# Edge-conditioned message passing followed by normalised relational graph convolution layers

A Trainium2 kernel in raw Bass, and a series of changes to it. Each change is traced through the code, then its result is given.

The kernel ranks edges into tiles of 128 records, scatters the records to DRAM, and then runs three message layers and three relation layers over `NG` groups of `GT` = 8 tiles. In each group the vector engine builds one-hot selectors, the tensor engine gathers node rows through them into PSUM and adds the resulting messages up with further one-hot matrices, and the scalar engine applies the activation or copies. The sync engine streams rows and records into four slots of `row_in` and `rec_in`, while gpsimd builds constants, issues the scatters and accumulates the relation sums. Many working buffers are carved from one SBUF arena that successive phases reuse. Semaphores order the engines: many start at `PRE` = 4, and a wait for group n asks for `done(n)` = n + 5, so waits for slots not yet used are already met.

## The inputs

The reference program's inputs, by name, type and shape:

~~~text
x: float32 [3125, 64]
src: int32 [100000]
dst: int32 [100000]
edge_attr_16: float32 [100000, 16]
edge_type_4: int32 [100000]
L0_gnn_W1e: float32 [144, 64]
L0_gnn_b1e: float32 [64]
L0_gnn_W2e: float32 [64, 64]
L0_gnn_b2e: float32 [64]
L0_gnn_W1n: float32 [128, 64]
L0_gnn_b1n: float32 [64]
L0_gnn_W2n: float32 [64, 64]
L0_gnn_b2n: float32 [64]
L1_gnn_W0: float32 [4, 64, 64]
L1_gnn_root0: float32 [64, 64]
L1_gnn_b0: float32 [64]
L1_gnn_W1: float32 [4, 64, 64]
L1_gnn_root1: float32 [64, 64]
L1_gnn_b1: float32 [64]
L1_gnn_W2: float32 [4, 64, 64]
L1_gnn_root2: float32 [64, 64]
L1_gnn_b2: float32 [64]
~~~

## The kernel

This version passes the check below. Parts that the changes do not touch are left out, as marked.

~~~python
from contextlib import ExitStack
import concourse.bass as bass
from concourse import mybir
ALU = mybir.AluOpType
ACT = mybir.ActivationFunctionType
X_AXIS = mybir.AxisListType.X
F32 = mybir.dt.float32
BF16 = mybir.dt.bfloat16
I32 = mybir.dt.int32
U32 = mybir.dt.uint32
I16 = mybir.dt.int16
P = 128
HID = 64
EPS = 1e-5
GT = 8
REC = HID + 4
SRCLOC, PLACE, TYPE, PT = HID, HID + 1, HID + 2, HID + 3
PER_BANK = 512 // REC
SPAN = 2
K3 = 3 * HID
ROWW = 2 * K3
def gnn_kernel(nc, x, src, dst, edge_attr, edge_type, W1e, b1e, W2e, b2e, W1n, b1n, W2n, b2n,
               rel_w, rel_root, rel_b, out):
    N = x.shape[0]
    E, ED = edge_attr.shape
    R = rel_w[0].shape[0]
    NB = -(-N // P)
    NP = NB * P
    LAST = N - (NB - 1) * P
    EP = 125
    EC = E // EP
    EG = EC // GT
    NS = -(-NB // SPAN)
    KEYS = NB * NS
    NG = -(-((E + KEYS * (P - 1)) // P + NB * (GT - 1)) // GT)
    NG += -NG % 4
    NT = NG * GT
    QUADS = NG // 4
    TP = NT // P
    GP = NG // 2
    BANKS = -(-NB // PER_BANK)
    CH = -(-NB // 4)
    ROOTS = -(-NB // 8)
    LAYERS = 3
    HC = 32
    CHUNKS = EC // HC
    assert EP * EC == E and EG % 2 == 0 and GT * ED == P and R == 4 and NT % P == 0 and GP <= P and EC % HC == 0
    recs = nc.dram_tensor("recs", [NT * P, REC], F32, kind="Internal").ap()
    ends_d = nc.dram_tensor("ends_d", [1, KEYS], F32, kind="Internal").ap()
    rows_d = nc.dram_tensor("rows_d", [2, NT, P], BF16, kind="Internal").ap()
    recs_by_group = recs.rearrange("(g p j) w -> p g (j w)", p=P, j=GT)
    rows_by_group = rows_d.rearrange("m (g j) p -> m g (j p)", j=GT)
    def chunk(c):
        return range(4 * c, min(4 * c + 4, NB))
    with ExitStack() as ctx:
        def sb(name, shape, dt=F32):
            return ctx.enter_context(nc.sbuf_tensor(name, shape, dt))
        def ps(name, shape, dt=F32):
            return ctx.enter_context(nc.psum_tensor(name, shape, dt))
        def sem(name):
            return ctx.enter_context(nc.semaphore(name))
# ... lines 62 to 106 left out
        WORDS = 27200
        arena = sb("arena", [P, WORDS])
        def carve(at, words, dt=F32, parts=P):
            assert at + words <= WORDS
            ap = arena[0:parts, at:at + words]
            return (ap if dt == F32 else ap.bitcast(dt)), at + words
# ... lines 113 to 148 left out
        for s in range(2):
# ... lines 150 to 153 left out
            t, at = carve(at, P, F32, EP)
            ea.append(t)
            t, at = carve(at, P, F32, P)
            ea_t.append(t)
        no_edge, at = carve(at, GT * REC)
        no_edge = no_edge.rearrange("p (j w) -> p j w", w=REC)
# ... lines 160 to 166 left out
        at = 0
        row_in, rec_in, ohT, oh, z, msg = [], [], [], [], [], []
        for s in range(4):
            t, at = carve(at, GT * P, BF16)
            row_in.append(t.rearrange("p (m e) -> p m e", m=2))
        for s in range(2):
            t, at = carve(at, 3 * GT * P // 2, BF16)
            ohT.append(t.rearrange("p (m e) -> p m e", m=3))
        loops_at = at
        for s in range(4):
            t, at = carve(at, GT * REC)
            rec_in.append(t.rearrange("p (j w) -> p j w", w=REC))
        for s in range(2):
            t, at = carve(at, GT * P)
            oh.append(t.rearrange("p (j n) -> p j n", n=P))
        for s in range(2):
            t, at = carve(at, GT * HID)
            z.append(t.rearrange("p (j f) -> p j f", f=HID))
        for s in range(2):
            t, at = carve(at, GT * REC)
            msg.append(t.rearrange("p (j w) -> p j w", w=REC))
        oh_b = []
        for s in range(2):
            t, at = carve(at, GT * P // 2, BF16)
            oh_b.append(t.rearrange("p (j n) -> p j n", n=P))
        mean_t, at = carve(at, NP, F32, HID + 1)
        hidden, at = carve(at, NP, F32, HID)
        mean_n, at = carve(at, NB * (HID + 1))
        mean_n = mean_n.rearrange("p (b w) -> p b w", b=NB)
        rows_sb, at = carve(at, TP * P, BF16)
        rows_sb = rows_sb.rearrange("q (m c p) -> q m c p", m=2, p=P)
        at = loops_at
        oh4, gb, part_sum, agg_t = [], [], [], []
        for s in range(2):
            t, at = carve(at, GT * R * P // 2, BF16)
            oh4.append(t.rearrange("p (j w) -> p j w", j=GT))
        for s in range(2):
            t, at = carve(at, GT * K3 // 2, BF16)
            gb.append(t.rearrange("p (j w) -> p j w", j=GT))
        for s in range(2):
            t, at = carve(at, R * HID)
            part_sum.append(t)
        acc, at = carve(at, NB * R * HID)
        for s in range(2):
            t, at = carve(at, GT * P)
            agg_t.append(t.rearrange("p (b m n) -> p b m n", b=4, m=2))
        tiles_i = sb("tiles_i", [NB, NS], I32)
        tiles_f = sb("tiles_f", [NB, NS])
# ... lines 215 to 236 left out
        def bank_blocks(c):
            return range(PER_BANK * c, min(PER_BANK * c + PER_BANK, NB))
        def bank_view(t, c, a, b):
            n = len(bank_blocks(c))
            return t[:, c, 0:n * REC].rearrange("p (i w) -> p i w", w=REC)[:, :, a:b]
# ... lines 242 to 309 left out
        stored = sem("stored")
        rec_loaded = [sem(f"rec_loaded{s}") for s in range(4)]
        rows_loaded = [sem(f"rows_loaded{s}") for s in range(4)]
        ohT_made = sem("ohT_made")
        gathered = sem("gathered")
        gat_read = sem("gat_read")
        z_ready = sem("z_ready")
        msg_ready = sem("msg_ready")
        oh_made = sem("oh_made")
        oh4_made = sem("oh4_made")
        oh_b_made = sem("oh_b_made")
        summed = sem("summed")
        acc_read = sem("acc_read")
        added = sem("added")
        PRE = 4
        def done(n):
            return n + 1 + PRE
        def group_loop(eng, body):
            body(0, 0)
            with eng.Fori(0, QUADS - 1) as i:
                for u in range(1, 5):
                    body(4 * i + u, u)
            for g in range(NG - 3, NG):
                body(g, g % 4)
        def uses(l, g, u):
            if isinstance(g, int):
                return QUADS * l + g // 4 + 1
            return None
        def nth_use(l, i, u):
            return 16 * (QUADS * l + i + u // 4 + 1)
        def ring_loop(eng, body):
            body(0, 0, 0)
            with eng.Fori(0, QUADS - 1) as i:
                for u in range(1, 5):
                    body(4 * i + u, u, i)
            for g in range(NG - 3, NG):
                body(g, g % 4, g // 4)
        block = ctx.enter_context(nc.Block())
        @block.sync
        def _(sp):
# ... lines 350 to 356 left out
            def load_attr(g, s):
                sp.wait_ge(ea_turned, done(g - 2))
                sp.dma_start(ea[s], attr[:, bass.ds(g * P, P)]).then_inc(ea_in[s], 16)
            sp.dma_start(ea[0], attr[:, 0:P]).then_inc(ea_in[0], 16)
            sp.dma_start(ea[1], attr[:, P:2 * P]).then_inc(ea_in[1], 16)
# ... lines 362 to 364 left out
            sp.dma_start(ends_b, ends_d.to_broadcast([P, KEYS])).then_inc(ends_in, 16)
            with sp.Fori(1, EG // 2) as i:
                for s in range(2):
                    load_attr(2 * i + s, s)
# ... lines 369 to 371 left out
            for s in range(2):
                sp.wait_ge(rec_stored[s], 16 * GT * (EG // 2))
            with sp.Fori(0, QUADS) as i:
                for u in range(4):
                    sp.wait_ge(meta_kept, done(4 * i + u - 4))
                    sp.dma_start(rec_in[u].rearrange("p j w -> p (j w)"),
                                 recs_by_group[:, bass.ds(4 * i + u, 1), :].rearrange("p a w -> p (a w)")
                                 ).then_inc(meta_loaded[u], 16)
            sp.wait_ge(rows_cast, TP // 2)
            for m in range(2):
                sp.dma_start(rows_d[m].rearrange("(c q) p -> q c p", q=P), rows_sb[:, m, :, :]
                             ).then_inc(rows_stored, 16)
            sp.wait_ge(meta_kept, done(NG - 1))
            sp.wait_ge(rows_stored, 32)
            for l in range(2 * LAYERS):
                with sp.Fori(0, QUADS) as i:
                    for u in range(4):
                        n = l * NG + 4 * i + u
                        sp.wait_ge(ohT_made, done(n - 4))
                        m = 2 if l < LAYERS else 1
                        sp.dma_start(row_in[u][:, 0:m, :],
                                     rows_by_group[0:m, bass.ds(4 * i + u, 1), :].rearrange("m a e -> a m e")
                                     .to_broadcast([P, m, GT * P])).then_inc(rows_loaded[u], 16)
                        if l < LAYERS:
                            sp.wait_ge(z_ready, done(n - 4))
                            sp.wait_ge(oh_b_made, done(n - 4))
                            sp.dma_start(rec_in[u].rearrange("p j w -> p (j w)"),
                                         recs_by_group[:, bass.ds(4 * i + u, 1), :].rearrange("p a w -> p (a w)")
                                         ).then_inc(rec_loaded[u], 16)
            sp.wait_ge(normed, 2)
            sp.dma_start(out[0:(NB - 1) * P, :].rearrange("(b p) f -> p b f", p=P),
                         hn[:, 0:NB - 1, :]).then_inc(stored, 16)
            sp.dma_start(out[(NB - 1) * P:N, :], hn[0:LAST, NB - 1, :]).then_inc(stored, 16)
            sp.wait_ge(stored, 32)
        @block.gpsimd
        def _(pool):
            pool.memset(ident[:], 0.0).then_inc(pool_step, 1)
            pool.memset(ones[:], 1.0).then_inc(pool_step, 1)
            pool.iota(iota_i[:], [[1, 512]], base=0, channel_multiplier=0).then_inc(consts_made, 1)
            pool.iota(lane_i[:], [[P, 2]], base=0, channel_multiplier=1).then_inc(consts_made, 1)
            pool.iota(tile_i[:], [[1, TP]], base=0, channel_multiplier=TP).then_inc(consts_made, 1)
            pool.iota(gtile_i[:], [[GT, 2]], base=0, channel_multiplier=2 * GT).then_inc(consts_made, 1)
            pool.wait_ge(pool_step, 2)
            pool.affine_select(out=ident[:], in_=ident[:], compare_op=ALU.not_equal, fill=1.0,
                               base=0, pattern=[[-1, P]], channel_multiplier=1).then_inc(consts_made, 1)
            pool.affine_select(out=before[:], in_=ones[:], compare_op=ALU.is_gt, fill=0.0,
                               base=0, pattern=[[1, P]], channel_multiplier=-1).then_inc(consts_made, 1)
            pool.sem_inc(added, PRE)
            pool.wait_ge(recs_blank, 16)
            with pool.Fori(0, EG // 2) as i:
                for s in range(2):
                    pool.wait_ge(rec_made, 2 * i + s + 1)
                    pool.sem_inc(scatter_go, 1)
                    for j in range(GT):
                        pool.indirect_dma_start(
                            recs, bass.IndirectOffsetOnAxis(ap=addr_out[s][:, j:j + 1].bitcast(U32), axis=0),
                            rec_out[s][:, j, :], None).then_inc(rec_stored[s], 16)
            pool.wait_ge(tables_in, 32)
            for k in range(LAYERS):
                if k == 0:
                    pool.wait_ge(normed, 1)
                else:
                    pool.wait_ge(layer_out, k)
                pool.memset(acc, 0.0).then_inc(acc_zeroed, 1)
                pool.wait_ge(acc_zeroed, k + 1)
                with pool.Fori(0, QUADS) as i:
                    for u in range(4):
                        m = k * NG + 4 * i + u
                        reg = pool.alloc_register(f"acc_at{k}_{u}")
                        pool.load([reg], goff[0:1, bass.ds(3 * (4 * i + u) + 2, 1)])
                        to = pool.snap(reg, min_val=0, max_val=R * HID * (NB - 1))
                        pool.wait_ge(acc_read, done(m))
                        pool.wait_ge(added, done(m - 1))
                        at = acc[:, bass.ds(to, R * HID)]
                        pool.tensor_tensor(at, at, part_sum[u % 2], ALU.add).then_inc(added, 1)
                        pool.free_register(reg)
        @block.scalar
        def _(act):
            act.wait_ge(zeroed, 1)
            act.dma_start(recs_by_group, no_edge.rearrange("p j w -> p (j w)").unsqueeze(1)
                          .to_broadcast([P, NG, GT * REC])).then_inc(recs_blank, 16)
            for i in range(GT):
                act.dma_start(we8[ED * i:ED * (i + 1), i, :], W1e[2 * HID:2 * HID + ED, :]).then_inc(weights_in, 16)
# ... lines 455 to 463 left out
            for c in range(CHUNKS):
                act.wait_ge(hist_mm, c + 1)
                act.copy(hist[:, HC * NS * c:HC * NS * (c + 1)], work[c % 4][0:NB, 0:HC * NS]).then_inc(hist_out, 1)
            for l in range(LAYERS):
                for m in range(2):
# ... lines 469 to 473 left out
            def turn_state(t):
                for c in range(CH):
                    w = P * len(chunk(c))
                    act.wait_ge(turn_mm, CH * t + c + 1)
                    act.copy(cat[0:HID, 512 * c:512 * c + w], work[c % 2][0:HID, 0:w]).then_inc(turn_out, 1)
            def split_terms(l):
                for c in range(CH + 1):
                    if c < CH:
                        n = len(chunk(c))
                        act.wait_ge(term_mm, CH * l + c + 1)
                        act.copy(table[:, 4 * c:4 * c + n, :, 0, :],
                                 work[c % 4][:, 0:P * n].rearrange("p (b m f) -> p b m f", b=n, m=2)
                                 ).then_inc(split_high, 1)
                    if c > 0:
                        n = len(chunk(c - 1))
                        act.wait_ge(split_rest, CH * l + c)
                        act.copy(table[:, 4 * c - 4:4 * c - 4 + n, :, 1, :], rest[:, 4 * c - 4:4 * c - 4 + n, :, :]
                                 ).then_inc(split_mid, 1)
            for q in (meta_kept, gat_read, msg_ready, oh_made):
                act.sem_inc(q, PRE)
            def rank_copies(g, s):
                act.wait_ge(hots_turned, g + 1)
                t = hot_turned[0:NB, :].rearrange("k (j e) -> k j e", e=P)[:, :, 0:EP]
                act.copy(bt_b[:, :, 0:EP], t)
                act.copy(bt_f[:, :, 0:EP], t).then_inc(hots_t_out, 1)
                act.wait_ge(ea_turned, done(g))
                act.copy(ea_t[s][:, 0:EP], ea_turned_ps[:, P * s:P * s + EP]).then_inc(ea_t_out, 1)
            for s in range(2):
                rank_copies(s, s)
            with act.Fori(1, EG // 2) as i:
                for s in range(2):
                    rank_copies(2 * i + s, s)
            turn_state(0)
            split_terms(0)
            with act.Fori(0, QUADS) as i:
                for u in range(4):
                    act.wait_ge(meta_loaded[u], 16 * i + 16)
                    act.copy(meta_t[:, bass.ds(GT * (4 * i + u), GT), :], rec_in[u][:, :, HID:REC]
                             ).then_inc(meta_kept, 1)
            for r in range(TP // 2):
                act.wait_ge(rows_turned, r + 1)
                act.copy(rows_sb.rearrange("q m c p -> q (m c p)")[:, 512 * r:512 * r + 512], work[r % 4]
                         ).then_inc(rows_cast, 1)
            for l in range(2 * LAYERS):
# ... lines 518 to 521 left out
                    if k == 0:
                        act.wait_ge(var_ready, 1)
                        act.activation(stat[:, 2, :], stat[:, 1, :], ACT.Sqrt, bias=eps[:, 0:1],
                                       scale=1.0 / HID).then_inc(sd_ready, 1)
                    turn_state(1 + k)
                with act.Fori(0, QUADS) as i:
                    for u in range(4):
                        n = l * NG + 4 * i + u
                        if l < LAYERS:
                            act.wait_ge(oh_b_made, done(n))
                            act.wait_ge(summed, done(n - 2))
                            act.copy(oh[u % 2], oh_b[u % 2]).then_inc(oh_made, 1)
                            act.wait_ge(z_ready, done(n))
                            act.activation(msg[u % 2][:, :, 0:HID], z[u % 2], ACT.Silu).then_inc(msg_ready, 1)
                        else:
                            act.wait_ge(summed, done(n - 2))
                            for h in range(2):
                                act.wait_ge(gathered, done(2 * n + h))
                                act.copy(gb[u % 2][:, 4 * h:4 * h + 4, :],
                                         gat[:, 1024 * h:1024 * h + 1024].rearrange("p (j w) -> p j w", j=4)
                                         [:, :, 0:K3]).then_inc(gat_read, 1)
                if l < LAYERS:
                    for c in range(CH):
                        w = P * len(chunk(c))
                        act.wait_ge(mean_turned, CH * l + c + 1)
                        act.copy(mean_t[:, 512 * c:512 * c + w], work[c % 2][0:HID + 1, 0:w]).then_inc(mean_t_out, 1)
                    for c in range(CH):
                        w = P * len(chunk(c))
                        act.wait_ge(agg_mm, CH * l + c + 1)
                        act.copy(cat[HID:P, 512 * c:512 * c + w], work[2 + c % 2][HID:P, 0:w]).then_inc(agg_out, 1)
                    for c in range(CH):
                        w = P * len(chunk(c))
                        act.wait_ge(hidden_mm, CH * l + c + 1)
                        act.activation(hidden[:, 512 * c:512 * c + w], work[c % 2][0:HID, 0:w], ACT.Silu,
                                       bias=b1n_c[:, 0:1]).then_inc(hidden_out, 1)
                else:
                    for c in range(CH):
                        n = len(chunk(c))
                        act.wait_ge(agg_turned, CH * k + c + 1)
                        for a in range(0, 2 * n, 4):
                            b = min(a + 4, 2 * n)
                            ins = act.copy(agg_t[c % 2].rearrange("p b m n -> p (b m n)")[:, a * P:b * P],
                                           accp[c % 2][:, a * P:b * P])
                        ins.then_inc(agg_t_out, 1)
# ... lines 566 to 569 left out
        def _(pe):
# ... lines 571 to 582 left out
            def turn_hots(g):
                pe.wait_ge(hots_made, g + 1)
                for j in range(GT):
                    ins = pe.transpose(hot_turned[0:NB, j * P:j * P + EP], b_hot[:, j, :], ident_b[0:EP, 0:EP])
                ins.then_inc(hots_turned, 1)
# ... lines 588 to 594 left out
            def rank(g, s, last=False):
                pe.wait_ge(hots_t_out, g + 1)
                for j in range(GT):
                    ins = pe.matmul(same[0:EP, j * P:j * P + EP], bt_b[:, j, 0:EP], bt_b[:, j, 0:EP],
                                    start=True, stop=True)
                ins.then_inc(same_mm, 1)
                pe.wait_ge(ea_in[s], 8 * (g - s) + 16)
                pe.wait_ge(ea_t_out, g)
                pe.transpose(ea_turned_ps[:, P * s:P * s + EP], ea[s], ident[0:EP, 0:EP]).then_inc(ea_turned, 1)
                pe.wait_ge(behind_made, g + 1)
                for j in range(GT):
                    at = found[0:EP, 16 * j:16 * j + NS]
                    pe.matmul(at, bt_f[:, j, 0:EP], hist[:, bass.ds(NS * GT * g + NS * j, NS)],
                              start=True, stop=False)
                    pe.matmul(at, bt_f[:, j, 0:EP], first[:], start=False, stop=False)
                    ins = pe.matmul(at, behind[:, j, 0:EP], s_hot[s][:, j, :], start=False, stop=True)
                ins.then_inc(rank_mm, 1)
                pe.wait_ge(ea_t_out, g + 1)
                pe.matmul(term_ps[s][0:EP, :], ea_t[s][:, 0:EP], we8[:].rearrange("p i f -> p (i f)"),
                          start=True, stop=True).then_inc(term_e_mm, 1)
                if not last:
                    turn_hots(g + 1)
# ... lines 617 to 643 left out
            def turn_state(t, state):
                for c in range(CH):
                    if c >= 2:
                        pe.wait_ge(turn_out, CH * t + c - 1)
                    for m, b in enumerate(chunk(c)):
                        ins = pe.transpose(work[c % 2][0:HID, m * P:(m + 1) * P], state[:, b, :], ident[:])
                    ins.then_inc(turn_mm, 1)
            def terms(l):
                for c in range(CH):
                    if c >= 4:
                        pe.wait_ge(split_rest, CH * l + c - 3)
                    for m, b in enumerate(chunk(c)):
                        ins = pe.matmul(work[c % 4][:, m * P:(m + 1) * P], cat[0:HID, b * P:(b + 1) * P],
                                        w_ab[:], start=True, stop=True)
                    ins.then_inc(term_mm, 1)
# ... lines 659 to 663 left out
            pe.wait_ge(split_low, CH)
            pe.wait_ge(meta_kept, done(NG - 1))
            for r in range(TP // 2):
                if r >= 4:
# ... lines 668 to 675 left out
            def load_off(tab, first_at, count, top):
                names[0] += 1
                regs = [pe.alloc_register(f"off{names[0]}_{j}") for j in range(count)]
                pe.load(regs, tab[0:1, bass.ds(first_at, count)])
                return regs, [pe.snap(r, min_val=0, max_val=t) for r, t in zip(regs, top)]
            for l in range(2 * LAYERS):
# ... lines 682 to 706 left out
                def gather(g, u, l=l):
# ... lines 708 to 710 left out
                    if l < LAYERS:
                        dregs, (dst_off,) = load_off(goff, 3 * g, 1, [ROWW * (NB - 1) + K3])
                        regs = regs + dregs
                    pe.wait_ge(ohT_made, done(n))
                    for j in range(GT):
                        if j % 4 == 0:
                            pe.wait_ge(gat_read, done(2 * (n - 1) + j // 4))
                        at = gat[:, 256 * j:256 * j + K3]
                        pe.matmul(at, ohT[s][:, 0, j * P:(j + 1) * P], table_flat[:, bass.ds(off[j], K3)],
                                  start=True, stop=False)
                        ins = pe.matmul(at, ohT[s][:, 1, j * P:(j + 1) * P], table_next[:, bass.ds(off[j], K3)],
                                        start=False, stop=l >= LAYERS)
                        if l < LAYERS:
                            ins = pe.matmul(at, ohT[s][:, 2, j * P:(j + 1) * P],
                                            table_flat[:, bass.ds(dst_off, K3)], start=False, stop=True)
                        if j % 4 == 3:
                            ins.then_inc(gathered, 1)
                    for r in regs:
                        pe.free_register(r)
                def add_up(g, u, l=l):
                    n = l * NG + g
                    s = u % 2
                    if l < LAYERS:
                        w = REC if l == 0 else HID
                        regs, (to,) = load_off(goff, 3 * g + 1, 1, [512 * (BANKS - 1) + REC * (PER_BANK - 1)])
                        pe.wait_ge(oh_made, done(n))
                        pe.wait_ge(msg_ready, done(n))
                        for j in range(GT):
                            ins = pe.matmul(sums[:, bass.ds(to, w)], oh[s][:, j, :], msg[s][:, j, 0:w],
                                            start=False, stop=True, skip_group_check=True)
                        ins.then_inc(summed, 1)
                        for r in regs:
                            pe.free_register(r)
                    else:
                        m = n - LAYERS * NG
                        pe.wait_ge(oh4_made, m + 1)
                        pe.wait_ge(gat_read, done(2 * n + 1))
                        pe.wait_ge(acc_read, done(m - 2))
                        for r in range(R):
                            for j in range(GT):
                                ins = pe.matmul(accp[s][:, 256 * r:256 * r + K3], oh4[s][:, j, r * P:(r + 1) * P],
                                                gb[s][:, j, :], start=j == 0, stop=j == GT - 1)
                        ins.then_inc(summed, 1)
                def stage(g, u):
                    gather(g, u)
                    if not isinstance(g, int) or g > 0:
                        add_up(g - 1, u - 1)
                group_loop(pe, stage)
                add_up(NG - 1, NG - 1)
                if l < LAYERS:
                    pe.wait_ge(mean_ready, l + 1)
# ... lines 762 to 789 left out
                    def relate(c):
                        pe.wait_ge(agg_t_out, CH * k + c + 1)
                        if c >= 4:
                            pe.wait_ge(rel_out, CH * k + c - 3)
                        for m, b in enumerate(chunk(c)):
                            at = work[c % 4][:, m * HID:(m + 1) * HID]
                            pe.matmul(at, cat[0:HID, b * P:(b + 1) * P], w_root[:, k, :], start=True, stop=False)
                            for q in range(2):
                                ins = pe.matmul(at, agg_t[c % 2][:, m, q, :], w_rel[:, k, q, :],
                                                start=False, stop=q == 1)
                        ins.then_inc(rel_mm, 1)
# ... lines 801 to 814 left out
        def _(dve):
            steps = [0]
            def step(ins):
                steps[0] += 1
                ins.then_inc(dve_step, 1)
                dve.wait_ge(dve_step, steps[0])
# ... lines 821 to 856 left out
            def rank_hots(g, s):
                cols = bass.ds(GT * g, GT)
                dve.tensor_tensor(b_hot, block_b[:, cols].unsqueeze(2).to_broadcast([EP, GT, NB]),
                                  iota_b[0:EP, 0:NB].unsqueeze(1).to_broadcast([EP, GT, NB]), ALU.is_equal)
                dve.tensor_tensor(s_hot[s], span_b[:, cols].unsqueeze(2).to_broadcast([EP, GT, NS]),
                                  iota_b[0:EP, 0:NS].unsqueeze(1).to_broadcast([EP, GT, NS]), ALU.is_equal
                                  ).then_inc(hots_made, 1)
# ... lines 864 to 890 left out
            STEPS = 7
            def rank(g, s, loaded=None, last=False):
                dve.wait_ge(same_mm, g + 1)
                dve.tensor_tensor(behind[:, :, 0:EP],
                                  same[0:EP, :].rearrange("p (j e) -> p j e", e=P)[:, :, 0:EP],
                                  not_before[0:EP, 0:EP].unsqueeze(1).to_broadcast([EP, GT, EP]),
                                  ALU.mult).then_inc(behind_made, 1)
                if not last:
                    rank_hots(g + 1, 1 - s)
                dve.wait_ge(rank_mm, g + 1)
                def kept(k, ins):
                    ins.then_inc(rank_step, 1)
                    dve.wait_ge(rank_step, STEPS * g + k)
                kept(1, dve.tensor_tensor(picked, found[0:EP, 0:16 * GT].rearrange("p (j k) -> p j k", k=16)
                                          [:, :, 0:NS], s_hot[s], ALU.mult))
                kept(2, dve.tensor_reduce(slot_f, picked, X_AXIS, ALU.add))
                kept(3, dve.tensor_copy(slot_i, slot_f))
                kept(4, dve.tensor_scalar(bits_i, slot_i, P - 1, 3, ALU.bitwise_and, ALU.logical_shift_left))
                kept(5, dve.scalar_tensor_tensor(out=bits_i, in0=slot_i, scalar=((1 << 21) - 1) & ~(GT * P - 1),
                                                 in1=bits_i, op0=ALU.bitwise_and, op1=ALU.bitwise_or))
                kept(6, dve.tensor_scalar(slot_i, slot_i, 7, GT - 1, ALU.logical_shift_right, ALU.bitwise_and))
                if loaded is not None:
                    dve.wait_ge(rec_stored[s], loaded)
                dve.tensor_tensor(addr_out[s], bits_i, slot_i, ALU.bitwise_or).then_inc(rank_step, 1)
                dve.tensor_copy(rec_out[s][:, :, HID:REC], meta[:, bass.ds(GT * g, GT), :])
                dve.wait_ge(term_e_mm, g + 1)
                dve.wait_ge(rank_step, STEPS * g + STEPS)
                dve.tensor_tensor(rec_out[s][:, :, 0:HID],
                                  term_ps[s][0:EP, :].rearrange("p (j f) -> p j f", j=GT),
                                  b1e_all[0:EP, :].unsqueeze(1).to_broadcast([EP, GT, HID]),
                                  ALU.add).then_inc(rec_made, 1)
# ... lines 922 to 924 left out
            for j in range(TP):
                step(dve.tensor_scalar(ends_scratch, ends_b, tile_f[:, j:j + 1], None, ALU.is_le, ALU.add,
                                       accum_out=key_f[:, j:j + 1]))
            step(dve.tensor_tensor(passed, tile_f[:].unsqueeze(2).to_broadcast([P, TP, NB - 1]),
# ... lines 929 to 940 left out
            dve.tensor_scalar(goff_i[:, :, 0], gblk_f[:], float(ROWW), float(K3), ALU.mult, ALU.add)
            dve.tensor_copy(goff_i[:, :, 1], gout_f[:])
            dve.tensor_scalar(goff_i[:, :, 2], gblk_f[:], float(R * HID), None, ALU.mult).then_inc(tables_made, 1)
            with dve.Fori(1, EG // 2 - 1) as i:
                for s in range(2):
                    rank(2 * i + s, s, 16 * GT * i)
            for s in range(2):
                rank(EG - 2 + s, s, 16 * GT * (EG // 2 - 1), last=s == 1)
            dve.wait_ge(rec_made, EG)
            for q in (ohT_made, z_ready, acc_read, oh_b_made):
                dve.sem_inc(q, PRE)
            def split_terms(l):
                for c in range(CH + 1):
                    if c < CH:
                        n = len(chunk(c))
                        dve.wait_ge(split_high, CH * l + c + 1)
                        dve.tensor_tensor(rest[:, 4 * c:4 * c + n, :, :],
                                          work[c % 4][:, 0:P * n].rearrange("p (b m f) -> p b m f", b=n, m=2),
                                          table[:, 4 * c:4 * c + n, :, 0, :], ALU.subtract).then_inc(split_rest, 1)
                    if c > 0:
                        n = len(chunk(c - 1))
                        dve.wait_ge(split_mid, CH * l + c)
                        dve.tensor_tensor(table[:, 4 * c - 4:4 * c - 4 + n, :, 2, :],
                                          rest[:, 4 * c - 4:4 * c - 4 + n, :, :],
                                          table[:, 4 * c - 4:4 * c - 4 + n, :, 1, :], ALU.subtract
                                          ).then_inc(split_low, 1)
            def split_state(state):
                step(dve.tensor_copy(table[:, 0:NB, 0, 0, :], state))
                step(dve.tensor_tensor(v[:], state, table[:, 0:NB, 0, 0, :], ALU.subtract))
                step(dve.tensor_copy(table[:, 0:NB, 0, 1, :], v[:]))
                dve.tensor_tensor(table[:, 0:NB, 0, 2, :], v[:], table[:, 0:NB, 0, 1, :], ALU.subtract
                                  ).then_inc(x_split, 1)
            def norm(t, res):
                step(dve.tensor_reduce(stat[:, 0, :], v[:], X_AXIS, ALU.add))
                step(dve.tensor_scalar(stat[:, 0, :], stat[:, 0, :], 1.0 / HID, None, ALU.mult))
                step(dve.tensor_tensor(v[:], v[:], stat[:, 0, :].unsqueeze(2).to_broadcast([P, NB, HID]),
                                       ALU.subtract))
                step(dve.tensor_tensor(res, v[:], v[:], ALU.mult))
                dve.tensor_reduce(stat[:, 1, :], res, X_AXIS, ALU.add).then_inc(var_ready, 1)
                dve.wait_ge(sd_ready, t)
                step(dve.reciprocal(stat[:, 3, :], stat[:, 2, :]))
                dve.tensor_tensor(res, v[:], stat[:, 3, :].unsqueeze(2).to_broadcast([P, NB, HID]),
                                  ALU.mult).then_inc(normed, 1)
            split_terms(0)
            for l in range(2 * LAYERS):
                if 0 < l < LAYERS:
                    split_terms(l)
                if l >= LAYERS:
                    k = l - LAYERS
                    if k == 0:
# ... lines 991 to 999 left out
                        dve.wait_ge(rel_in, 16 * 6 * LAYERS)
                    else:
                        dve.wait_ge(layer_out, k)
                    split_state(x1 if k == 0 else hn)
                def transposed_hots(g, u, i, l=l):
                    n = l * NG + g
                    s = u % 2
                    dve.wait_ge(rows_loaded[u % 4], nth_use(l, i, u) if not isinstance(g, int)
                                else 16 * (QUADS * l + g // 4 + 1))
                    dve.wait_ge(gathered, done(2 * (n - 2) + 1))
                    m = 2 if l < LAYERS else 1
                    for h in range(2):
                        ins = dve.tensor_scalar(ohT[s][:, h, :], row_in[u % 4][:, 0, :], lane[:, h:h + 1], None,
                                                ALU.is_equal)
                    if l < LAYERS:
                        ins = dve.tensor_scalar(ohT[s][:, 2, :], row_in[u % 4][:, 1, :], lane[:, 0:1], None,
                                                ALU.is_equal)
                    ins.then_inc(ohT_made, 1)
                def messages(g, u, i, l=l):
                    n = l * NG + g
                    s = u % 2
                    rec = rec_in[u % 4]
                    dve.wait_ge(rec_loaded[u % 4], nth_use(l, i, u) if not isinstance(g, int)
                                else 16 * (QUADS * l + g // 4 + 1))
                    dve.wait_ge(oh_made, done(n - 2))
                    for j in range(GT):
                        ins = dve.tensor_scalar(oh_b[s][:, j, :], iota_b[:], rec[:, j, PLACE:PLACE + 1], None,
                                                ALU.is_equal)
                    ins.then_inc(oh_b_made, 1)
                    dve.wait_ge(msg_ready, done(n - 2))
                    for h in range(2):
                        dve.wait_ge(gathered, done(2 * n + h))
                        dve.tensor_reduce(z[s][:, 4 * h:4 * h + 4, :],
                                          gat[:, 1024 * h:1024 * h + 1024].rearrange("p (j w) -> p j w", j=4)
                                          [:, :, 0:K3].rearrange("p j (k f) -> p j f k", k=3),
                                          X_AXIS, ALU.add).then_inc(gat_read, 1)
                    if l == 0:
                        dve.wait_ge(summed, done(n - 2))
                        dve.tensor_tensor(msg[s][:, :, HID:REC], iota_r[:].unsqueeze(1).to_broadcast([P, GT, R]),
                                          rec[:, :, TYPE:TYPE + 1].to_broadcast([P, GT, R]), ALU.is_equal)
                    dve.wait_ge(gat_read, done(2 * n + 1))
                    dve.tensor_tensor(z[s], z[s], rec[:, :, 0:HID], ALU.add).then_inc(z_ready, 1)
                def type_hots(g, u, l=l):
                    n = l * NG + g
                    s = u % 2
                    dve.wait_ge(summed, done(n - 2))
                    for j in range(GT):
                        ins = dve.tensor_scalar(oh4[s][:, j, :], iota_s[:],
                                                meta_t[:, bass.ds(GT * g + j, 1), PT - HID], None, ALU.is_equal)
                    ins.then_inc(oh4_made, 1)
                def sum_parts(g, u, l=l):
                    n = l * NG + g
                    m = n - LAYERS * NG
                    s = u % 2
                    dve.wait_ge(summed, done(n))
                    dve.wait_ge(added, done(m - 2))
                    dve.tensor_reduce(part_sum[s].rearrange("p (r f) -> p r f", r=R),
                                      accp[s].rearrange("p (r w) -> p r w", r=R)[:, :, 0:K3]
                                      .rearrange("p r (k f) -> p r f k", k=3), X_AXIS, ALU.add).then_inc(acc_read, 1)
                def group(g, u, i):
                    known = isinstance(g, int)
                    if not known or g < NG - 1:
                        transposed_hots(g + 1, u + 1, i)
                    if l < LAYERS:
                        messages(g, u, i)
                    else:
                        type_hots(g, u)
                        if not known or g > 0:
                            sum_parts(g - 1, u - 1)
                transposed_hots(0, 0, 0)
                ring_loop(dve, group)
                if l < LAYERS:
                    dve.wait_ge(summed, done(l * NG + NG - 1))
                    if l == 0:
                        for c in range(BANKS):
# ... lines 1075 to 1077 left out
                            ins = dve.tensor_scalar(inv_cnt[:, bs[0]:bs[-1] + 1, :], bank_view(sums_v, c, HID, REC),
                                                    1.0, None, ALU.max)
                        step(ins)
                        dve.reciprocal(inv_cnt[:], inv_cnt[:])
                        dve.tensor_scalar(mean_n[:, :, HID], deg[:, 0, :], 1.0, None, ALU.min)
                        step(dve.tensor_scalar(deg[:, 1, :], deg[:, 0, :], 1.0, None, ALU.max))
                        step(dve.reciprocal(deg[:, 2, :], deg[:, 1, :]))
# ... lines 1085 to 1096 left out
                else:
                    sum_parts(NG - 1, NG - 1)
                    dve.wait_ge(added, done((k + 1) * NG - 1))
                    for c in range(CH):
                        b, e = chunk(c)[0], chunk(c)[-1] + 1
# ... lines 1102 to 1112 left out
                    if k < LAYERS - 1:
                        dve.tensor_scalar(hn, hn, 0.0, None, ALU.max).then_inc(layer_out, 1)
                    else:
                        step(dve.tensor_tensor(v[:], v[:], x1, ALU.add))
                        norm(2, hn)
_L0 = ['L0_gnn_' + n for n in ('W1e', 'b1e', 'W2e', 'b2e', 'W1n', 'b1n', 'W2n', 'b2n')]
_INS = ['x', 'src', 'dst', 'edge_attr_16', 'edge_type_4'] + _L0 + [
    f'L1_gnn_{n}{l}' for n in ('W', 'root', 'b') for l in range(3)]
def kernel(**inputs):
# ... lines 1122 to 1127 left out
    for name in _INS:
        a = _np.ascontiguousarray(inputs[name])
        arrays[f"in_{name}_dram"] = a
        args.append(nc.dram_tensor(f"in_{name}_dram", a.shape, _mybir.dt.from_np(a.dtype), kind="ExternalInput").ap())
    out = nc.dram_tensor("out_0_dram", args[0].shape, _mybir.dt.float32, kind="ExternalOutput").ap()
# ... lines 1133 to 1136 left out
~~~

## The check

Each version is built for the chip and then run in the instruction-level simulator with its race detector on. The run must end, and the outputs must be finite and agree with the reference within bounds. A version can fail by a data race (a PSUM bank conflict among them), a semaphore race, a deadlock, NaN or inf, wrong values, a read of memory that it has not written, or a refusal by the build. The simulator fills memory that was never written with NaN and refuses most reads of bytes that still belong to an earlier tile.

## Change 1, to the kernel above

~~~diff
--- before.py
+++ after.py
@@ -185,10 +185,6 @@
         for s in range(2):
             t, at = carve(at, GT * REC)
             msg.append(t.rearrange("p (j w) -> p j w", w=REC))
-        oh_b = []
-        for s in range(2):
-            t, at = carve(at, GT * P // 2, BF16)
-            oh_b.append(t.rearrange("p (j n) -> p j n", n=P))
         mean_t, at = carve(at, NP, F32, HID + 1)
         hidden, at = carve(at, NP, F32, HID)
         mean_n, at = carve(at, NB * (HID + 1))
@@ -316,8 +312,7 @@
         z_ready = sem("z_ready")
         msg_ready = sem("msg_ready")
         oh_made = sem("oh_made")
-        oh4_made = sem("oh4_made")
-        oh_b_made = sem("oh_b_made")
+        oh_go = sem("oh_go")
         summed = sem("summed")
         acc_read = sem("acc_read")
         added = sem("added")
@@ -394,7 +389,7 @@
                                      .to_broadcast([P, m, GT * P])).then_inc(rows_loaded[u], 16)
                         if l < LAYERS:
                             sp.wait_ge(z_ready, done(n - 4))
-                            sp.wait_ge(oh_b_made, done(n - 4))
+                            sp.wait_ge(oh_made, done(n - 4))
                             sp.dma_start(rec_in[u].rearrange("p j w -> p (j w)"),
                                          recs_by_group[:, bass.ds(4 * i + u, 1), :].rearrange("p a w -> p (a w)")
                                          ).then_inc(rec_loaded[u], 16)
@@ -416,7 +411,8 @@
                                base=0, pattern=[[-1, P]], channel_multiplier=1).then_inc(consts_made, 1)
             pool.affine_select(out=before[:], in_=ones[:], compare_op=ALU.is_gt, fill=0.0,
                                base=0, pattern=[[1, P]], channel_multiplier=-1).then_inc(consts_made, 1)
-            pool.sem_inc(added, PRE)
+            for q in (oh_made, added):
+                pool.sem_inc(q, PRE)
             pool.wait_ge(recs_blank, 16)
             with pool.Fori(0, EG // 2) as i:
                 for s in range(2):
@@ -426,6 +422,18 @@
                         pool.indirect_dma_start(
                             recs, bass.IndirectOffsetOnAxis(ap=addr_out[s][:, j:j + 1].bitcast(U32), axis=0),
                             rec_out[s][:, j, :], None).then_inc(rec_stored[s], 16)
+            pool.wait_ge(meta_kept, done(NG - 1))
+            for l in range(LAYERS):
+                with pool.Fori(0, QUADS) as i:
+                    for u in range(4):
+                        n = l * NG + 4 * i + u
+                        pool.wait_ge(rec_loaded[u], 16 * (QUADS * l + 1) + 16 * i)
+                        pool.wait_ge(summed, done(n - 2))
+                        pool.sem_inc(oh_go, 1)
+                        for j in range(GT):
+                            ins = pool.tensor_scalar(oh[u % 2][:, j, :], iota_f[:], rec_in[u][:, j, PLACE:PLACE + 1],
+                                                     None, ALU.is_equal)
+                        ins.then_inc(oh_made, 1)
             pool.wait_ge(tables_in, 32)
             for k in range(LAYERS):
                 if k == 0:
@@ -489,7 +497,7 @@
                         act.wait_ge(split_rest, CH * l + c)
                         act.copy(table[:, 4 * c - 4:4 * c - 4 + n, :, 1, :], rest[:, 4 * c - 4:4 * c - 4 + n, :, :]
                                  ).then_inc(split_mid, 1)
-            for q in (meta_kept, gat_read, msg_ready, oh_made):
+            for q in (meta_kept, gat_read, msg_ready):
                 act.sem_inc(q, PRE)
             def rank_copies(g, s):
                 act.wait_ge(hots_turned, g + 1)
@@ -528,10 +536,8 @@
                     for u in range(4):
                         n = l * NG + 4 * i + u
                         if l < LAYERS:
-                            act.wait_ge(oh_b_made, done(n))
+                            act.wait_ge(z_ready, done(n))
                             act.wait_ge(summed, done(n - 2))
-                            act.copy(oh[u % 2], oh_b[u % 2]).then_inc(oh_made, 1)
-                            act.wait_ge(z_ready, done(n))
                             act.activation(msg[u % 2][:, :, 0:HID], z[u % 2], ACT.Silu).then_inc(msg_ready, 1)
                         else:
                             act.wait_ge(summed, done(n - 2))
@@ -743,7 +749,7 @@
                             pe.free_register(r)
                     else:
                         m = n - LAYERS * NG
-                        pe.wait_ge(oh4_made, m + 1)
+                        pe.wait_ge(oh_made, done(n))
                         pe.wait_ge(gat_read, done(2 * n + 1))
                         pe.wait_ge(acc_read, done(m - 2))
                         for r in range(R):
@@ -947,7 +953,7 @@
             for s in range(2):
                 rank(EG - 2 + s, s, 16 * GT * (EG // 2 - 1), last=s == 1)
             dve.wait_ge(rec_made, EG)
-            for q in (ohT_made, z_ready, acc_read, oh_b_made):
+            for q in (ohT_made, z_ready, acc_read):
                 dve.sem_inc(q, PRE)
             def split_terms(l):
                 for c in range(CH + 1):
@@ -1019,13 +1025,6 @@
                     n = l * NG + g
                     s = u % 2
                     rec = rec_in[u % 4]
-                    dve.wait_ge(rec_loaded[u % 4], nth_use(l, i, u) if not isinstance(g, int)
-                                else 16 * (QUADS * l + g // 4 + 1))
-                    dve.wait_ge(oh_made, done(n - 2))
-                    for j in range(GT):
-                        ins = dve.tensor_scalar(oh_b[s][:, j, :], iota_b[:], rec[:, j, PLACE:PLACE + 1], None,
-                                                ALU.is_equal)
-                    ins.then_inc(oh_b_made, 1)
                     dve.wait_ge(msg_ready, done(n - 2))
                     for h in range(2):
                         dve.wait_ge(gathered, done(2 * n + h))
@@ -1033,6 +1032,8 @@
                                           gat[:, 1024 * h:1024 * h + 1024].rearrange("p (j w) -> p j w", j=4)
                                           [:, :, 0:K3].rearrange("p j (k f) -> p j f k", k=3),
                                           X_AXIS, ALU.add).then_inc(gat_read, 1)
+                    dve.wait_ge(rec_loaded[u % 4], nth_use(l, i, u) if not isinstance(g, int)
+                                else 16 * (QUADS * l + g // 4 + 1))
                     if l == 0:
                         dve.wait_ge(summed, done(n - 2))
                         dve.tensor_tensor(msg[s][:, :, HID:REC], iota_r[:].unsqueeze(1).to_broadcast([P, GT, R]),
@@ -1046,7 +1047,7 @@
                     for j in range(GT):
                         ins = dve.tensor_scalar(oh4[s][:, j, :], iota_s[:],
                                                 meta_t[:, bass.ds(GT * g + j, 1), PT - HID], None, ALU.is_equal)
-                    ins.then_inc(oh4_made, 1)
+                    ins.then_inc(oh_made, 1)
                 def sum_parts(g, u, l=l):
                     n = l * NG + g
                     m = n - LAYERS * NG
~~~

The change has gpsimd write `oh` directly in the message layers, replacing the vector engine's `oh_b` and the scalar engine's copy, and uses `oh_made` for `oh4` too. Two things are to be checked: whether the gpsimd and vector increments of `oh_made` never overlap and match every `done(n)` wait, and whether `rec_in[u]` is reloaded only after both of its readers have finished.

`oh_made` starts at `PRE` = 4 from `pool.sem_inc(q, PRE)`; the scalar engine no longer raises it. Gpsimd adds 1 on the eighth `tensor_scalar` of each group, so 4 + n + 1 meets `pe.wait_ge(oh_made, done(n))`, which asks for n + 5. Leaving `l` = 2, the vector engine passes `dve.wait_ge(summed, done(l * NG + NG - 1))`. That increment follows the tensor engine's wait for 3·NG + 4, which is every gpsimd increment. The first `type_hots` then makes 3·NG + 5, exactly `done(3 * NG)`, so the two writers never overlap.

`rec_in[u]` is reused four groups later. Gpsimd reads its `PLACE` column; the vector engine reads `TYPE` and `0:HID`, and its last read raises `z_ready`. Before the reload sync waits for `z_ready` and `oh_made` at `done(n - 4)` = n + 1, the count after group n − 4. By the Trainium skill's GPSIMD Engine Reference, each core takes instructions in order and an instruction completes when all eight cores have, so the eighth increment covers all eight reads. Both readers first wait for their slot's `rec_loaded` count.

Verdict: it passes the check.

Result: the version passed the check.

## Change 2, on top of change 1

~~~diff
--- before.py
+++ after.py
@@ -312,7 +312,6 @@
         z_ready = sem("z_ready")
         msg_ready = sem("msg_ready")
         oh_made = sem("oh_made")
-        oh_go = sem("oh_go")
         summed = sem("summed")
         acc_read = sem("acc_read")
         added = sem("added")
@@ -389,7 +388,6 @@
                                      .to_broadcast([P, m, GT * P])).then_inc(rows_loaded[u], 16)
                         if l < LAYERS:
                             sp.wait_ge(z_ready, done(n - 4))
-                            sp.wait_ge(oh_made, done(n - 4))
                             sp.dma_start(rec_in[u].rearrange("p j w -> p (j w)"),
                                          recs_by_group[:, bass.ds(4 * i + u, 1), :].rearrange("p a w -> p (a w)")
                                          ).then_inc(rec_loaded[u], 16)
@@ -427,11 +425,10 @@
                 with pool.Fori(0, QUADS) as i:
                     for u in range(4):
                         n = l * NG + 4 * i + u
-                        pool.wait_ge(rec_loaded[u], 16 * (QUADS * l + 1) + 16 * i)
                         pool.wait_ge(summed, done(n - 2))
-                        pool.sem_inc(oh_go, 1)
                         for j in range(GT):
-                            ins = pool.tensor_scalar(oh[u % 2][:, j, :], iota_f[:], rec_in[u][:, j, PLACE:PLACE + 1],
+                            ins = pool.tensor_scalar(oh[u % 2][:, j, :], iota_f[:],
+                                                     meta_t[:, bass.ds(GT * (4 * i + u) + j, 1), PLACE - HID],
                                                      None, ALU.is_equal)
                         ins.then_inc(oh_made, 1)
             pool.wait_ge(tables_in, 32)
~~~

The change has gpsimd take the place column from `meta_t` instead of `rec_in[u]`, and drops its `rec_loaded` wait, `oh_go` and the sync engine's `oh_made` wait. Two things are to be checked: whether gpsimd's reads of `meta_t` and writes of `oh` stay ordered after earlier work on those bytes, and whether `z_ready` alone covers every reader of `rec_in[u]` before its reload.

`meta_t` is filled by scalar copies, one `meta_kept` increment per group above `PRE` = 4. `pool.wait_ge(meta_kept, done(NG - 1))` asks for NG + 4, which is all of them, and no later printed line writes `meta_t`. Row `GT * (4 * i + u) + j`, column `PLACE - HID` = 1, is the place word copied from `HID:REC`. The same wait guards `oh`: those copies follow record loads that sync issues after `rec_stored` has counted every scatter, and each scatter follows `rec_made`, so the ranking phase has left the arena. Later reuse is held by `pool.wait_ge(summed, done(n - 2))`, since `add_up` of group n − 2 is the last reader of `oh[u % 2]`.

Inside the layers `rec_in[u]` now has one reader, `messages`: `TYPE` at `l == 0`, then `0:HID` in the add that raises `z_ready`. The vector queue is in order, so `done(n - 4)` = n + 1 covers both reads of group n − 4. For n below 4 `PRE` meets it, and the earlier scalar reads are covered by sync's own `sp.wait_ge(meta_kept, done(NG - 1))`.

Verdict: it passes the check.

Result: the version passed the check.

## Change 3, on top of change 1

~~~diff
--- before.py
+++ after.py
@@ -422,18 +422,6 @@
                         pool.indirect_dma_start(
                             recs, bass.IndirectOffsetOnAxis(ap=addr_out[s][:, j:j + 1].bitcast(U32), axis=0),
                             rec_out[s][:, j, :], None).then_inc(rec_stored[s], 16)
-            pool.wait_ge(meta_kept, done(NG - 1))
-            for l in range(LAYERS):
-                with pool.Fori(0, QUADS) as i:
-                    for u in range(4):
-                        n = l * NG + 4 * i + u
-                        pool.wait_ge(rec_loaded[u], 16 * (QUADS * l + 1) + 16 * i)
-                        pool.wait_ge(summed, done(n - 2))
-                        pool.sem_inc(oh_go, 1)
-                        for j in range(GT):
-                            ins = pool.tensor_scalar(oh[u % 2][:, j, :], iota_f[:], rec_in[u][:, j, PLACE:PLACE + 1],
-                                                     None, ALU.is_equal)
-                        ins.then_inc(oh_made, 1)
             pool.wait_ge(tables_in, 32)
             for k in range(LAYERS):
                 if k == 0:
~~~

The change removes the gpsimd loop over the message layers that compares `iota_f` with the place column of `rec_in`. Two things are to be checked: whether `oh` is written and `oh_made` reaches `done(n)` before `add_up` multiplies by `oh` in those layers, and whether the sync engine's `oh_made` wait before each reload of `rec_in[u]` can be met.

`oh_made` holds 4 from `pool.sem_inc(q, PRE)`. With the loop gone no printed line writes `oh`, and the only increment left is in `type_hots`, which the vector engine reaches at `l` = 3. The tensor engine runs `gather` for groups 0 and 1 and then `add_up` of group 0, whose `pe.wait_ge(oh_made, done(n))` needs 5. It stops there. The vector engine completes `messages` for groups 0 and 1; for group 2 it waits on `gathered` at `done(4)`, the fifth increment above `PRE`. Two gathers have made four, two each, and `gather` of group 2 stands behind the blocked `add_up`. The vector engine therefore never leaves layer 0 for `type_hots`, and each engine waits for the other. The unwritten `oh` is a second fault, but the wait stands in front of the matmul that would read it.

Sync's reload wait `done(n - 4)` is 1 to 4 for n = 0 to 3 and passes on `PRE`. At n = 4 it needs 5 and stops on the same missing increment.

Verdict: it deadlocks.

Result: the version deadlocked.

~~~text
DeadlockException: Deadlock detected!
simulate(): machine quiescent with 7 timeline(s) still parked — deadlock:
  Core 0: PE waits for DVE, DVE waits for PE.
  The program has branches, so an instruction said to be still to come may never run.
  Core 0: PE is stuck at I-3395 (EventSemaphore, just before kernel.py:733): oh_made (Sem187) is 4 and must be >= 5. DVE I-12965 (TensorScalarPtr, kernel.py:1036) would add 1, but comes 333 instructions after I-12356, where DVE is stuck; 23 more instructions would add to it.
  Core 0: DVE is stuck at I-12356 (TensorReduce, kernel.py:1019): gathered (Sem183) is 8 and must be >= 9. PE I-3325 (Matmult, kernel.py:718) adds 1 on each pass of its loop, and PE is stuck in that loop at I-3395; 93 more instructions would add to it.
[cut]
~~~
